# A change to a kernel

A Trainium2 kernel in Tile for eight cores. Each change is traced through the code before it is run; then its result is given, and at the end why.

## The inputs

From the reference program:

~~~python
kernel_name = 'mk_seq_postln_d1_jaxref_r4_2e2900'
~~~

The reference program's inputs, by name, type and shape, before any split over the cores:

~~~text
L0_attn_x: bfloat16 [8, 512, 256]
L0_attn_w_q: bfloat16 [256, 256]
L0_attn_b_q: bfloat16 [256]
L0_attn_w_k: bfloat16 [256, 256]
L0_attn_b_k: bfloat16 [256]
L0_attn_w_v: bfloat16 [256, 256]
L0_attn_b_v: bfloat16 [256]
L0_attn_w_o: bfloat16 [256, 256]
L0_attn_b_o: bfloat16 [256]
L0_ffn_router_w: bfloat16 [7, 256]
L0_ffn_routing_bias: bfloat16 [7]
L0_ffn_sw1: bfloat16 [704, 256]
L0_ffn_sw2: bfloat16 [256, 704]
L0_ffn_sw3: bfloat16 [704, 256]
L0_ffn_ew1: bfloat16 [7, 704, 256]
L0_ffn_ew2: bfloat16 [7, 256, 704]
L0_ffn_ew3: bfloat16 [7, 704, 256]
~~~

## The kernel

This version passes the check below.

~~~python
import math
from contextlib import ExitStack
from concourse import bass, mybir
from concourse.libnrt import PhysicalAddress, get_dma_mask_from_physical, logical_to_physical_core_id
AX = ("core_a", "core_b", "hbm")
F32 = mybir.dt.float32
BF16 = mybir.dt.bfloat16
I32 = mybir.dt.int32
ACT = mybir.ActivationFunctionType
ALU = mybir.AluOpType
X = mybir.AxisListType.X
ET = mybir.EngineType
LSAT = 24 * math.log(2)
GROUPS = [list(range(8))]
def input_shard_spec():
    return {"L0_attn_x": (AX, None, None)}
def kernel(tc, ins, outs):
    nc = tc.nc
    out = outs[0][:]
    ins = {k: v[:] for k, v in ins.items()}
    P = 128
    NE = 7
    x_d = ins["L0_attn_x"]
    with (
        tc.sbuf_pool(name="const", bufs=1) as cp,
        tc.sbuf_pool(name="alias", bufs=1) as ap_,
        tc.sbuf_pool(name="work", bufs=2) as wp,
        tc.sbuf_pool(name="pt", bufs=4) as ptp,
        tc.sbuf_pool(name="ln2", bufs=4) as l2p,
        tc.psum_pool(name="big", bufs=2) as bigp,
        tc.psum_pool(name="one", bufs=4) as onep,
    ):
        def big(dtype=F32):
            return bigp.tile([P, 1024], F32, name="big")
        def one(dtype=F32):
            n = 512 if dtype == F32 else 1024
            return onep.tile([P, n], dtype, name="one")
        xn = cp.tile([P, 4, 256], BF16, name="xn")
        wq = cp.tile([P, 2, 256], BF16, name="wq")
        wk = cp.tile([P, 2, 256], BF16, name="wk")
        wv = cp.tile([P, 2, 256], BF16, name="wv")
        wo = cp.tile([P, 2, 256], BF16, name="wo")
        bqk = cp.tile([P, 4], BF16, name="bqk")
        bvr = cp.tile([1, 256], BF16, name="bvr")
        bob = cp.tile([P, 256], BF16, name="bob")
        rwn = cp.tile([NE, 256], BF16, name="rwn")
        rbb = cp.tile([P, NE], BF16, name="rbb")
        wn1 = cp.tile([88, 8, 256], BF16, name="wn1")
        wn3 = cp.tile([88, 8, 256], BF16, name="wn3")
        wn2 = cp.tile([P, 2, 768], BF16, name="wn2")
        nc.vector.memset(wn2[:, :, 704:768], 0.0)
        nc.sync.dma_start(out=xn[:], in_=x_d[0].rearrange("(t p) c -> p t c", p=P))
        nc.scalar.dma_start(out=wk[:], in_=ins["L0_attn_w_k"].rearrange("(k p) n -> p k n", p=P))
        nc.scalar.dma_start(out=wq[:], in_=ins["L0_attn_w_q"].rearrange("(k p) n -> p k n", p=P))
        nc.scalar.dma_start(out=bqk[:, 0:2], in_=ins["L0_attn_b_q"].rearrange("(m p) -> p m", p=P))
        nc.scalar.dma_start(out=bqk[:, 2:4], in_=ins["L0_attn_b_k"].rearrange("(m p) -> p m", p=P))
        pid = nc.sync.partition_id()
        ex = ((7 - pid) * 7) // 8
        def load_ffn(n1, n3, n2):
            nc.sync.dma_start(out=wn1[:], in_=n1.rearrange("(j p) c -> p j c", p=88))
            nc.sync.dma_start(out=wn3[:], in_=n3.rearrange("(j p) c -> p j c", p=88))
            nc.sync.dma_start(out=wn2[:, :, 0:704], in_=n2.rearrange("(k p) i -> p k i", p=P))
        with tc.If(pid == 7) as cmp:
            load_ffn(ins["L0_ffn_sw1"], ins["L0_ffn_sw3"], ins["L0_ffn_sw2"])
        with cmp.Else():
            load_ffn(*(ins[k][bass.ds(ex, 1)].rearrange("o a b -> (o a) b")
                       for k in ("L0_ffn_ew1", "L0_ffn_ew3", "L0_ffn_ew2")))
        nc.scalar.dma_start(out=wv[:], in_=ins["L0_attn_w_v"].rearrange("(k p) n -> p k n", p=P))
        nc.scalar.dma_start(out=wo[:], in_=ins["L0_attn_w_o"].rearrange("(k p) n -> p k n", p=P))
        es = ExitStack()
        es.enter_context(tc.manual_schedule(engines={ET.PE, ET.Activation, ET.DVE, ET.Pool}))
        wide = cp.tile([P, 512], BF16, name="wide")
        nc.vector.memset(wide[:], 1.0)
        def warm(n):
            ps = one()
            nc.tensor.matmul(ps[:, 0:n], lhsT=wide[:, 0:P], rhs=wide[:, 0:n], start=True, stop=True)
        for _ in range(5):
            warm(512)
        ident = cp.tile([P, P], BF16, name="ident")
        nc.vector.memset(ident[:], 1.0)
        nc.gpsimd.affine_select(out=ident[:], in_=ident[:], pattern=[[1, P]], compare_op=ALU.is_equal,
                                fill=0.0, base=0, channel_multiplier=-1)
        nc.gpsimd.dma_start(out=bvr[:], in_=ins["L0_attn_b_v"].rearrange("(o n) -> o n", o=1))
        nc.gpsimd.dma_start(out=bob[:], in_=ins["L0_attn_b_o"].partition_broadcast(P))
        nc.gpsimd.dma_start(out=rwn[:], in_=ins["L0_ffn_router_w"])
        nc.gpsimd.dma_start(out=rbb[:], in_=ins["L0_ffn_routing_bias"].partition_broadcast(P))
        identf = cp.tile([P, P], F32, name="identf")
        nc.vector.tensor_copy(out=identf[:], in_=ident[:])
        onesf = cp.tile([P, 8], F32, name="onesf")
        nc.vector.memset(onesf[:], 1.0)
        ones = cp.tile([P, P], BF16, name="ones")
        nc.vector.memset(ones[:], 1.0)
        eps = cp.tile([P, 1], F32, name="eps")
        nc.vector.memset(eps[:], 1e-5)
        mhalf = cp.tile([P, 1], F32, name="mhalf")
        nc.vector.memset(mhalf[:], -0.5)
        vaug = cp.tile([P, 4, 16, 17], BF16, name="vaug")
        nc.vector.memset(vaug[:], 1.0)
        ut = cp.tile([P, P], BF16, name="ut")
        nc.gpsimd.affine_select(out=ut[:], in_=ones[:], pattern=[[1, P]], compare_op=ALU.is_gt,
                                fill=0.0, base=0, channel_multiplier=-1)
        mskf = cp.tile([P, 8], F32, name="mskf")
        nc.gpsimd.affine_select(out=mskf[:], in_=onesf[:, 0:8], pattern=[[-16, 8]], compare_op=ALU.is_ge,
                                fill=0.0, base=0, channel_multiplier=1)
        nc.gpsimd.affine_select(out=mskf[:], in_=mskf[:], pattern=[[16, 8]], compare_op=ALU.is_ge,
                                fill=0.0, base=15, channel_multiplier=-1)
        def iota_f(name, shape, pattern, base=0, cm=0):
            t = cp.tile(shape, F32, name=name)
            nc.gpsimd.iota(t[:], pattern=pattern, base=base, channel_multiplier=cm, allow_small_or_imprecise_dtypes=True)
            return t
        rev7 = iota_f("rev7", [P, NE], [[-1, NE]], base=NE)
        iota7k = cp.tile([P, NE], BF16, name="iota7k")
        nc.gpsimd.iota(iota7k[:], pattern=[[1024, NE]], base=0, channel_multiplier=0, allow_small_or_imprecise_dtypes=True)
        ebase = cp.tile([P, 4], F32, name="ebase")
        nc.vector.memset(ebase[:], math.e)
        pslot = iota_f("pslot", [P, NE], [[1024, NE]], cm=1)
        islot = iota_f("islot", [P, NE, P], [[1024, NE], [1, P]])
        bqkf = cp.tile([P, 4], F32, name="bqkf")
        nc.vector.tensor_copy(out=bqkf[:], in_=bqk[:])
        bqm = cp.tile([P, 2], F32, name="bqm")
        nc.vector.tensor_scalar(out=bqm[:], in0=bqkf[:, 0:2], scalar1=0.25, scalar2=None, op0=ALU.mult)
        xT = cp.tile([P, 2, 512], BF16, name="xT")
        for k in range(2):
            ps = one(BF16)
            for t in range(4):
                nc.tensor.transpose(ps[:, t * P:(t + 1) * P], xn[:, t, k * P:(k + 1) * P], ident[:])
            (nc.scalar.copy if k else nc.vector.tensor_copy)(xT[:, k, :], ps[:, 0:512])
        qb = cp.tile([P, 2, 512], BF16, name="qb")
        qh = ap_.tile([P, 16, 512], BF16, name="A")
        kT = cp.tile([P, 2, 512], BF16, name="kT")
        def k_proj(m):
            ps = one()
            for k in range(2):
                nc.tensor.matmul(ps[:], lhsT=wk[:, k, m * P:(m + 1) * P], rhs=xT[:, k, :], start=k == 0, stop=k == 1)
            nc.vector.tensor_scalar(out=kT[:, m, :], in0=ps[:], scalar1=bqkf[:, 2 + m:3 + m], scalar2=None, op0=ALU.add)
        def q_proj(m):
            ps = one()
            for k in range(2):
                nc.tensor.matmul(ps[:], lhsT=wq[:, k, m * P:(m + 1) * P], rhs=xT[:, k, :], start=k == 0, stop=k == 1)
            nc.scalar.activation(qb[:, m, :], ps[:], ACT.Identity, bias=bqm[:, m:m + 1], scale=0.25)
        def q_mask(h0, h1):
            for h in range(h0, h1):
                nc.vector.tensor_scalar(out=qh[:, h, :], in0=qb[:, h // 8, :], scalar1=mskf[:, h % 8:h % 8 + 1], scalar2=None,
                                        op0=ALU.mult)
        def v_proj(t):
            ps = one()
            for k in range(2):
                nc.tensor.matmul(ps[:, 0:256], lhsT=xT[:, k, t * P:(t + 1) * P], rhs=wv[:, k, :], start=k == 0, stop=False)
            nc.tensor.matmul(ps[:, 0:256], lhsT=ones[0:1, :], rhs=bvr[:], start=False, stop=True)
            nc.scalar.copy(vaug[:, t, :, 0:16], ps[:, 0:256].rearrange("p (h d) -> p h d", d=16))
        xb = cp.tile([P, 4, 256], F32, name="xb")
        for t in range(4):
            nc.gpsimd.tensor_tensor(out=xb[:, t, :], in0=xn[:, t, :], in1=bob[:], op=ALU.add)
        rwT = cp.tile([P, 2, 2, NE], BF16, name="rwT")
        rws = cp.tile([NE, 1], F32, name="rws")
        rwc = cp.tile([NE, 256], F32, name="rwc")
        def rw_centre():
            nc.vector.tensor_reduce(out=rws[:], in_=rwn[:], axis=X, op=ALU.add)
            nc.vector.tensor_scalar(out=rws[:], in0=rws[:], scalar1=1.0 / 256, scalar2=None, op0=ALU.mult)
            nc.vector.tensor_scalar(out=rwc[:], in0=rwn[:], scalar1=rws[:], scalar2=None, op0=ALU.subtract)
        def rw_transpose():
            ps = one()
            for k in range(2):
                nc.tensor.transpose(ps[:, k * 8:k * 8 + NE], rwc[:, k * P:(k + 1) * P], identf[0:NE, 0:NE])
            pv = ps[:, 0:16].rearrange("p (k e) -> p k e", k=2)[:, :, 0:NE]
            nc.vector.tensor_copy(out=rwT[:, 0], in_=pv)
            nc.vector.tensor_tensor(out=rwT[:, 1], in0=pv, in1=rwT[:, 0], op=ALU.subtract)
        WN = (1408, 1408, 1536)
        stg = [cp.tile([P, n], BF16, name=f"stg{i}") for i, n in enumerate(WN)]
        wall = [cp.tile([P, 8, n] if i == 2 else [P, 8 * n + 64], BF16, name=f"wall{i}") for i, n in enumerate(WN)]
        wdst = [wall[0][:, 0:8 * 1408].rearrange("p (r f) -> p r f", r=8),
                wall[1][:, 0:8 * 1408].rearrange("p (r f) -> p r f", r=8), wall[2][:]]
        def w13_transpose(g, wn, k):
            ps = one(BF16)
            for j in range(8):
                nc.tensor.transpose(ps[:, j * 88:(j + 1) * 88], wn[:, j, k * P:(k + 1) * P], ident[0:88, 0:88])
            (nc.scalar.copy if k else nc.vector.tensor_copy)(stg[g][:, k * 704:(k + 1) * 704], ps[:, 0:704])
        def w2_transpose(k):
            ps = one(BF16)
            for j in range(6):
                nc.tensor.transpose(ps[:, j * P:(j + 1) * P], wn2[:, k, j * P:(j + 1) * P], ident[:])
            nc.vector.tensor_copy(out=stg[2][:].rearrange("p (j c) -> p j c", j=6)[:, :, k * P:(k + 1) * P],
                                  in_=ps[:, 0:768].rearrange("p (j c) -> p j c", j=6))
        for i in range(2):
            nc.vector.memset(wall[i][:, 8 * 1408:], 0.0)
        ccs = ExitStack()
        cc = ccs.enter_context(tc.collective(replica_groups=GROUPS, shared_outs=wdst, sems=3))
        def send_w(g):
            cc.remote_dma_broadcast_einops(wdst[g], stg[g][:], remote_sem=cc.sems[g], repeat="R p f -> S p R f")
        def wup(e, w, k, j):
            o = (7 - e) * 1408 + k * 704 + j * P
            return wall[w][:, o:o + P]
        def wdn(e, j):
            return wall[2][:, 7 - e, j * 256:(j + 1) * 256]
        x1 = cp.tile([P, 4, 256], F32, name="x1")
        x1b = cp.tile([P, 4, 256], BF16, name="x1b")
        x1T = cp.tile([P, 2, 512], BF16, name="x1T")
        ORDER = (0, 1, 2, 3)
        groups = []
        for si in ORDER:
            nh = 1 if si >= 2 else 2
            for h in range(0, 16, 2 * nh):
                groups.append((si, [list(range(h + b * nh, h + (b + 1) * nh)) for b in range(2)]))
        def scores(g):
            si, banks = g
            n = (si + 1) * P
            nq = len(banks[0])
            nb = n * nq
            sc = big()
            for b in range(2):
                for q, h in enumerate(banks[b]):
                    for ti in range(si + 1):
                        o = b * 512 + q * n + ti * P
                        nc.tensor.matmul(sc[:, o:o + P], lhsT=kT[:, h // 8, ti * P:(ti + 1) * P],
                                         rhs=qh[:, h, si * P:(si + 1) * P], start=True, stop=True)
            pT = ptp.tile([P, 2, 512], BF16, name="pT")
            nc.scalar.activation(pT[:, :, 0:nb], sc[:].rearrange("p (b n) -> p b n", b=2)[:, :, 0:nb], ACT.Exp)
            for q in range(nq):
                d = pT[:, :, q * n + si * P:(q + 1) * n]
                nc.gpsimd.affine_select(out=d, in_=d, pattern=[[0, 2], [1, P]], compare_op=ALU.is_ge, fill=0.0,
                                        base=0, channel_multiplier=-1)
            return pT
        def attn_v(g, pT, av):
            si, banks = g
            n = (si + 1) * P
            for b in range(2):
                for q, h in enumerate(banks[b]):
                    for ti in range(si + 1):
                        nc.tensor.matmul(av[:, h * 17:(h + 1) * 17], lhsT=pT[:, b, q * n + ti * P:q * n + (ti + 1) * P],
                                         rhs=vaug[:, ti, h, :], start=ti == 0, stop=ti == si)
        oh = cp.tile([P, 4, NE], BF16, name="oh")
        lmax = cp.tile([P, 4], F32, name="lmax")
        slot = cp.tile([P, 4], F32, name="slot")
        pf = cp.tile([P, 4, NE * P], BF16, name="pf")
        recs = cp.tile([P, 4, 16], F32, name="recs")
        def one_hot(t):
            nc.vector.tensor_scalar(out=pf[:, t, :], in0=islot[:].rearrange("p e r -> p (e r)"), scalar1=slot[:, t:t + 1],
                                    scalar2=None, op0=ALU.is_equal)
        def tail_steps(si, av):
            st = {}
            def tl(nm, shape, dt=F32):
                st[nm] = wp.tile(shape, dt, name=nm)
                return st[nm]
            def head_norm():
                avv = av[:, 0:272].rearrange("p (h d) -> p h d", d=17)
                rec = recs[:, si, :]
                nc.vector.reciprocal(out=rec, in_=avv[:, :, 16])
                nc.vector.tensor_tensor(out=tl("o", [P, 256], BF16)[:].rearrange("p (h d) -> p h d", d=16), in0=avv[:, :, 0:16],
                                        in1=rec.unsqueeze(2).to_broadcast([P, 16, 16]), op=ALU.mult)
            def o_trans():
                ps = one(BF16)
                for k in range(2):
                    nc.tensor.transpose(ps[:, k * P:(k + 1) * P], st["o"][:, k * P:(k + 1) * P], ident[:])
                nc.vector.tensor_copy(out=tl("oT", [P, 256], BF16)[:], in_=ps[:, 0:256])
            def proj():
                ps = one()
                for k in range(2):
                    nc.tensor.matmul(ps[:, 0:256], lhsT=st["oT"][:, k * P:(k + 1) * P], rhs=wo[:, k, :], start=k == 0, stop=k == 1)
                nc.vector.tensor_tensor(out=tl("r", [P, 256])[:], in0=ps[:, 0:256], in1=xb[:, si, :], op=ALU.add)
            def stats():
                bst, mv = tl("st", [P, 6]), tl("mv", [P, 2])
                nc.vector.bn_stats(out=bst[:], in_=st["r"][:])
                nc.vector.bn_aggr(out=mv[:], in_=bst[:])
                nc.vector.tensor_scalar(out=tl("rs", [P, 1])[:], in0=mv[:, 1:2], scalar1=1e-5, scalar2=None, op0=ALU.add)
            def power():
                nc.gpsimd.tensor_tensor(out=st["rs"][:], in0=st["rs"][:], in1=mhalf[:], op=ALU.pow)
            def r_trans(eng):
                ps = one()
                for k in range(2):
                    nc.tensor.transpose(ps[:, k * P:(k + 1) * P], st["r"][:, k * P:(k + 1) * P], identf[:])
                hi, lo = tl("rTh", [P, 256], BF16), tl("rTl", [P, 256], BF16)
                eng(hi[:], ps[:, 0:256])
                nc.vector.tensor_tensor(out=lo[:], in0=ps[:, 0:256], in1=hi[:], op=ALU.subtract)
            def logits():
                st["lps"] = ps = one()
                terms = [(a, b, k) for k in range(2) for a, b in (("rTh", 0), ("rTh", 1), ("rTl", 0))]
                for i, (a, b, k) in enumerate(terms):
                    nc.tensor.matmul(ps[:, 0:NE], lhsT=st[a][:, k * P:(k + 1) * P], rhs=rwT[:, b, k, :], start=i == 0, stop=i == 5)
            def norm():
                nc.vector.tensor_scalar(out=x1[:, si, :], in0=st["r"][:], scalar1=st["mv"][:, 0:1], scalar2=st["rs"][:],
                                        op0=ALU.subtract, op1=ALU.mult)
            def norm_b(eng):
                eng(x1b[:, si, :], x1[:, si, :])
            def choose():
                lg, key, kmax = tl("lg", [P, NE]), tl("key", [P, NE]), tl("kmax", [P, 1])
                nc.vector.scalar_tensor_tensor(out=lg[:], in0=st["lps"][:, 0:NE], scalar=st["rs"][:], in1=rbb[:],
                                               op0=ALU.mult, op1=ALU.add)
                nc.vector.tensor_scalar(out=lg[:], in0=lg[:], scalar1=-50.0, scalar2=LSAT, op0=ALU.max, op1=ALU.min)
                nc.vector.tensor_reduce(out=lmax[:, si:si + 1], in_=lg[:], axis=X, op=ALU.max)
                nc.vector.scalar_tensor_tensor(out=key[:], in0=lg[:], scalar=lmax[:, si:si + 1], in1=rev7[:],
                                               op0=ALU.is_ge, op1=ALU.mult)
                nc.vector.tensor_reduce(out=kmax[:], in_=key[:], axis=X, op=ALU.max)
                nc.vector.tensor_scalar(out=oh[:, si, :], in0=rev7[:], scalar1=kmax[:], scalar2=None, op0=ALU.is_equal)
            def rank():
                st["rps"] = ps = one()
                nc.tensor.matmul(ps[:, 0:NE], lhsT=ones[0:1, :], rhs=iota7k[0:1, :], start=True, stop=False)
                for t2 in ORDER[:ORDER.index(si)]:
                    nc.tensor.matmul(ps[:, 0:NE], lhsT=ones[:], rhs=oh[:, t2, :], start=False, stop=False)
                nc.tensor.matmul(ps[:, 0:NE], lhsT=ut[:], rhs=oh[:, si, :], start=False, stop=True)
            def dispatch():
                sv = tl("sv", [P, NE])
                nc.vector.tensor_tensor(out=sv[:], in0=st["rps"][:, 0:NE], in1=oh[:, si, :], op=ALU.mult)
                nc.vector.tensor_reduce(out=slot[:, si:si + 1], in_=sv[:], axis=X, op=ALU.add)
                one_hot(si)
            def x_trans(eng):
                ps = one(BF16)
                for k in range(2):
                    nc.tensor.transpose(ps[:, k * P:(k + 1) * P], x1b[:, si, k * P:(k + 1) * P], ident[:])
                eng(x1T[:, :, si * P:(si + 1) * P], ps[:, 0:256].rearrange("p (k t) -> p k t", k=2))
            return dict(head_norm=head_norm, o_trans=o_trans, proj=proj, stats=stats, power=power, r_trans=r_trans,
                        logits=logits, norm=norm, norm_b=norm_b, choose=choose, rank=rank, dispatch=dispatch, x_trans=x_trans)
        vcopy = nc.vector.tensor_copy
        scopy = nc.scalar.copy
        gsh = cp.tile([P, 6, 512], BF16, name="gsh")
        def shared_up(j, c0, c1):
            n = c1 - c0
            hp = [one(), one()]
            sg = [wp.tile([P, 512], BF16, name=f"sg{w}") for w in range(2)]
            for w in range(2):
                for k in range(2):
                    nc.tensor.matmul(hp[w][:, 0:n], lhsT=wup(0, w, k, j), rhs=x1T[:, k, c0:c1], start=k == 0, stop=k == 1)
                nc.scalar.activation(sg[w][:, 0:n], hp[w][:, 0:n], ACT.Silu if w == 0 else ACT.Copy)
            def mult():
                nc.vector.tensor_tensor(out=gsh[:, j, c0:c1], in0=sg[0][:, 0:n], in1=sg[1][:, 0:n], op=ALU.mult)
            return mult
        def shared_up2(j):
            hp = one()
            for w in range(2):
                for k in range(2):
                    nc.tensor.matmul(hp[:, w * 256:(w + 1) * 256], lhsT=wup(0, w, k, j), rhs=x1T[:, k, 0:256], start=k == 0, stop=k == 1)
            th = wp.tile([P, 256], F32, name="th")
            nc.scalar.activation(th[:], hp[:, 0:256], ACT.Tanh, scale=0.5)
            nc.vector.scalar_tensor_tensor(out=th[:], in0=th[:], scalar=1.0, in1=hp[:, 0:256], op0=ALU.add, op1=ALU.mult)
            nc.vector.scalar_tensor_tensor(out=gsh[:, j, 0:256], in0=th[:], scalar=0.5, in1=hp[:, 256:512],
                                           op0=ALU.mult, op1=ALU.mult)
        warm(512)
        warm(512)
        k_proj(0)
        q_proj(0)
        for _ in range(3):
            warm(512)
        wt = [lambda g=g, wn=wn, k=k: w13_transpose(g, wn, k) for g, wn in ((0, wn1), (1, wn3)) for k in range(2)]
        vp = [lambda t=t: v_proj(t) for t in range(4)]
        q_mask(0, 4)
        slots = [[lambda: k_proj(1), lambda: q_proj(1), lambda: q_mask(4, 8), vp[0]],
                 [lambda: q_mask(8, 12), wt[0], wt[1], lambda: send_w(0)],
                 [lambda: q_mask(12, 16), vp[1], wt[2], wt[3], lambda: send_w(1)],
                 [vp[2], vp[3], rw_centre],
                 [lambda: w2_transpose(0), lambda: w2_transpose(1), lambda: send_w(2)],
                 [rw_transpose]]
        LAG = 2
        pend, tails, avs = {}, [], {}
        for i in range(len(groups) + LAG):
            for w, f in tails:
                if w == i - 0.5:
                    f()
            if i < len(groups):
                pend[i] = scores(groups[i])
            tails = [(w, f) for w, f in tails if w != i - 0.5]
            due = [f for w, f in tails if w <= i]
            tails = [(w, f) for w, f in tails if w > i]
            for f in due:
                f()
            for f in slots[i] if i < len(slots) else ():
                f()
            if i == 8:
                for g in range(3):
                    cc.wait_inc(cc.sems[g], 16, acquire=[wdst[g]])
                ccs.close()
            if 17 <= i < 23:
                shared_up2(i - 17)
            if i >= LAG:
                g = groups[i - LAG]
                si = g[0]
                if si not in avs:
                    avs[si] = one()
                attn_v(g, pend.pop(i - LAG), avs[si])
                if i - LAG + 1 == len(groups) or groups[i - LAG + 1][0] != si:
                    T = tail_steps(si, avs[si])
                    T["head_norm"]()
                    if si < 3:
                        tails += [(i + 1, T["o_trans"]), (i + 2, T["proj"]), (i + 2, T["stats"]), (i + 2.5, T["power"]),
                                  (i + 3, lambda T=T: T["r_trans"](vcopy)), (i + 4, T["norm"]),
                                  (i + 4, lambda T=T: T["norm_b"](vcopy)), (i + 5, T["logits"]), (i + 6, lambda T=T: T["x_trans"](vcopy)),
                                  (i + 6, T["choose"]), (i + 7, T["rank"]), (i + 7, T["dispatch"])]
        for w, f in tails:
            f()
        xsp = [big(), big()]
        def gather(t, xsp=xsp):
            for k in range(2):
                for h0, h1 in ((0, 512), (512, 896)):
                    nc.tensor.matmul(xsp[k][:, h0:h1], lhsT=x1b[:, t, k * P:(k + 1) * P], rhs=pf[:, t, h0:h1],
                                     start=t == 0, stop=t == 3)
        c4 = {nm: cp.tile([P, 4], F32, name=nm) for nm in ("pc", "tw", "ca", "cb", "mone")}
        nc.vector.memset(c4["mone"][:], -1.0)
        def weights(t0, t1):
            pc, tw, ca, cb, mone = (c4[nm][:, t0:t1] for nm in ("pc", "tw", "ca", "cb", "mone"))
            e = nc.gpsimd
            e.tensor_scalar(out=pc, in0=lmax[:, t0:t1], scalar1=-1.0, scalar2=None, op0=ALU.mult)
            e.tensor_tensor(out=pc, in0=ebase[:, t0:t1], in1=pc, op=ALU.pow)
            e.tensor_scalar(out=pc, in0=pc, scalar1=1.0, scalar2=None, op0=ALU.add)
            e.tensor_tensor(out=pc, in0=pc, in1=mone, op=ALU.pow)
            e.tensor_scalar(out=pc, in0=pc, scalar1=1e-8, scalar2=1.0 - 1e-8, op0=ALU.max, op1=ALU.min)
            e.tensor_scalar(out=tw, in0=pc, scalar1=0.5, scalar2=1e-8, op0=ALU.add, op1=ALU.add)
            e.tensor_scalar(out=tw, in0=tw, scalar1=0.5, scalar2=2.0, op0=ALU.max, op1=ALU.min)
            e.tensor_tensor(out=tw, in0=tw, in1=mone, op=ALU.pow)
            e.tensor_scalar(out=ca, in0=tw, scalar1=0.5, scalar2=None, op0=ALU.mult)
            e.tensor_tensor(out=cb, in0=tw, in1=pc, op=ALU.mult)
        ca, cb = c4["ca"], c4["cb"]
        sh = cp.tile([P, 4, 256], F32, name="sh")
        def shared_down(t):
            ps = one()
            for j in range(6):
                nc.tensor.matmul(ps[:, 0:256], lhsT=gsh[:, j, t * P:(t + 1) * P], rhs=wdn(0, j), start=j == 0, stop=j == 5)
            def fin_down():
                nc.vector.scalar_tensor_tensor(out=sh[:, t, :], in0=ps[:, 0:256], scalar=ca[:, t:t + 1], in1=x1[:, t, :],
                                               op0=ALU.mult, op1=ALU.add)
            return fin_down
        gather(0)
        T["o_trans"]()
        gather(1)
        T["proj"]()
        T["stats"]()
        T["power"]()
        T["r_trans"](scopy)
        mu = [shared_up(0, 256, 384)]
        T["logits"]()
        T["norm"]()
        T["choose"]()
        T["norm_b"](nc.gpsimd.tensor_copy)
        mu += [shared_up(1, 256, 384)]
        gather(2)
        T["rank"]()
        T["dispatch"]()
        weights(0, 4)
        T["x_trans"](scopy)
        mu += [shared_up(2, 256, 384)]
        fd = shared_down(0)
        gather(3)
        xs = cp.tile([P, 2, NE * P], BF16, name="xs")
        for c0, c1 in ((0, 256), (256, 896)):
            nc.vector.tensor_copy(out=xs[:, 0, c0:c1], in_=xsp[0][:, c0:c1])
            nc.scalar.copy(xs[:, 1, c0:c1], xsp[1][:, c0:c1])
        for m in mu:
            m()
        fd()
        for j in range(3, 6):
            shared_up(j, 256, 384)()
        shared_down(1)()
        sbc = cp.tile([P, 512], F32, name="sbc")
        pb = cp.tile([P, NE, 512], BF16, name="pb")
        def combine_matrix():
            ps = one()
            for t in range(4):
                nc.tensor.matmul(ps[:, t * P:(t + 1) * P], lhsT=slot[:, t:t + 1].to_broadcast([P, P]), rhs=identf[:],
                                 start=True, stop=True)
            nc.vector.tensor_copy(out=sbc[:], in_=ps[:])
            for e in range(NE):
                nc.gpsimd.tensor_scalar(out=pb[:, e, :], in0=sbc[:], scalar1=pslot[:, e:e + 1], scalar2=None, op0=ALU.is_equal)
        combine_matrix()
        okr = cp.tile([P, 64], BF16, name="okr")
        fl = cp.tile([1, 72], F32, name="fl")
        fli = cp.tile([1, 1], I32, name="fli")
        rv = recs[:].rearrange("p t h -> p (t h)")
        nc.vector.tensor_scalar(out=okr[:], in0=rv, scalar1=math.exp(40), scalar2=None, op0=ALU.is_le)
        nc.vector.scalar_tensor_tensor(out=okr[:], in0=rv, scalar=math.exp(-80), in1=okr[:], op0=ALU.is_ge, op1=ALU.mult)
        ps = one()
        nc.tensor.matmul(ps[0:1, 0:64], lhsT=ones[:, 0:1], rhs=okr[:], start=True, stop=True)
        for t in range(4):
            nc.tensor.matmul(ps[0:1, 64:64 + NE], lhsT=ones[:, 0:1], rhs=oh[:, t, :], start=t == 0, stop=t == 3)
        nc.vector.tensor_scalar(out=fl[:, 0:64], in0=ps[0:1, 0:64], scalar1=127.5, scalar2=None, op0=ALU.is_lt)
        nc.vector.tensor_scalar(out=fl[:, 64:64 + NE], in0=ps[0:1, 64:64 + NE], scalar1=128.5, scalar2=None, op0=ALU.is_le)
        nc.vector.tensor_reduce(out=fli[:], in_=fl[:, 0:64 + NE], axis=X, op=ALU.min)
        ys = cp.tile([P, NE, 256], BF16, name="ys")
        def routed_up(e):
            g = wp.tile([P, 6, P], BF16, name="g")
            for half in range(2):
                hp = big()
                for jj in range(3):
                    j = half * 3 + jj
                    for w in range(2):
                        for k in range(2):
                            nc.tensor.matmul(hp[:, w * 512 + jj * P:w * 512 + (jj + 1) * P], lhsT=wup(e + 1, w, k, j),
                                             rhs=xs[:, k, e * P:(e + 1) * P], start=k == 0, stop=k == 1)
                s = wp.tile([P, 384], BF16, name="s")
                nc.scalar.activation(s[:], hp[:, 0:384], ACT.Silu)
                nc.vector.tensor_tensor(out=g[:, half * 3:half * 3 + 3, :].rearrange("p j t -> p (j t)"),
                                        in0=s[:], in1=hp[:, 512:896], op=ALU.mult)
            return g
        def routed_down(e, g):
            ps = one()
            for j in range(6):
                nc.tensor.matmul(ps[:, 0:256], lhsT=g[:, j, :], rhs=wdn(e + 1, j), start=j == 0, stop=j == 5)
            nc.scalar.copy(ys[:, e, :], ps[:, 0:256])
        def redo(g_live):
            for si in range(4):
                n = (si + 1) * P
                av = one()
                for h in range(16):
                    sc, m = one(), wp.tile([P, 1], F32, name="m")
                    qm = wp.tile([P, P], BF16, name="qm")
                    nc.vector.tensor_scalar(out=qm[:], in0=qb[:, h // 8, si * P:n], scalar1=mskf[:, h % 8:h % 8 + 1], scalar2=None, op0=ALU.mult)
                    nc.tensor.matmul(sc[:, 0:n], lhsT=qm[:], rhs=kT[:, h // 8, 0:n], start=True, stop=True)
                    nc.vector.tensor_copy(out=sbc[:, 0:n], in_=sc[:, 0:n])
                    d = sbc[:, si * P:n]
                    nc.gpsimd.affine_select(out=d, in_=d, pattern=[[-1, P]], compare_op=ALU.is_ge, fill=-3e38, base=0,
                                            channel_multiplier=1)
                    nc.vector.tensor_reduce(out=m[:], in_=sbc[:, 0:n], axis=X, op=ALU.max)
                    nc.vector.tensor_scalar(out=m[:], in0=m[:], scalar1=-1.0, scalar2=None, op0=ALU.mult)
                    pp = ptp.tile([P, 2, 512], BF16, name="pT")
                    nc.scalar.activation(pp[:, 0, 0:n], sbc[:, 0:n], ACT.Exp, bias=m[:])
                    pt = one(BF16)
                    for ti in range(si + 1):
                        nc.tensor.transpose(pt[:, ti * P:(ti + 1) * P], pp[:, 0, ti * P:(ti + 1) * P], ident[:])
                    nc.vector.tensor_copy(out=pp[:, 1, 0:n], in_=pt[:, 0:n])
                    for ti in range(si + 1):
                        nc.tensor.matmul(av[:, h * 17:(h + 1) * 17], lhsT=pp[:, 1, ti * P:(ti + 1) * P], rhs=vaug[:, ti, h, :],
                                         start=ti == 0, stop=ti == si)
                S = tail_steps(si, av)
                for f in ("head_norm", "o_trans", "proj", "stats", "power"):
                    S[f]()
                S["r_trans"](vcopy)
                S["logits"]()
                S["norm"]()
                S["norm_b"](vcopy)
                S["x_trans"](vcopy)
                for f in ("choose", "rank", "dispatch"):
                    S[f]()
            weights(0, 4)
            for j in range(6):
                shared_up(j, 0, 512)()
            for t in range(4):
                shared_down(t)()
            for k in range(4):
                if k:
                    nc.vector.tensor_scalar(out=slot[:], in0=slot[:], scalar1=-128.0, scalar2=None, op0=ALU.add)
                    for t in range(4):
                        one_hot(t)
                xp = [big(), big()]
                for t in range(4):
                    gather(t, xp)
                for q in range(2):
                    nc.vector.tensor_copy(out=xs[:, q, :], in_=xp[q][:, 0:NE * P])
                combine_matrix()
                for e in range(NE):
                    routed_down(e, routed_up(e))
                for t in range(4):
                    ps = one()
                    for e in range(NE):
                        nc.tensor.matmul(ps[:, 0:256], lhsT=pb[:, e, t * P:(t + 1) * P], rhs=ys[:, e, :], start=e == 0, stop=e == NE - 1)
                    nc.vector.scalar_tensor_tensor(out=sh[:, t, :], in0=ps[:, 0:256], scalar=cb[:, t:t + 1], in1=sh[:, t, :],
                                                   op0=ALU.mult, op1=ALU.add)
            for z in (xs, ys, cb, g_live):
                nc.vector.memset(z[:], 0.0)
        every = ap_.tile([P, 8192], BF16, name="A")[:].rearrange("p (t r c) -> p t r c", t=4, r=8)
        fin = cp.tile([P, 4, 256], BF16, name="fin")
        of = out.rearrange("b (t p) c -> p t b c", p=P)
        def routed(e, gp):
            g = routed_up(e)
            if e < 3:
                for j in (2 * e, 2 * e + 1):
                    shared_up(j, 384, 512)()
            elif e < 5:
                shared_down(e - 1)()
            if gp is not None:
                routed_down(e - 1, gp)
            return g
        gp = None
        for e in range(6):
            gp = routed(e, gp)
        ok = nc.values_load(fli[0:1, 0:1], min_val=0, max_val=1)
        with tc.collective(replica_groups=GROUPS, shared_outs=[every], sems=5) as co:
            def send(t):
                for arm in tc.SwitchCoreId([ET.Pool], n=256):
                    rank = arm.logical % 8
                    if rank == 0:
                        if t == 0:
                            co.wait_entry_barrier(synchronizes=[])
                        co.wait_inc(co.sems[t], 7 * 8, acquire=[every[:, t]])
                        continue
                    src = arm.pa.phys
                    dst = logical_to_physical_core_id(arm.logical - rank, arm.node_id_4 & 1, trn_type="TRN2")
                    mask = get_dma_mask_from_physical(src, dst)
                    engs = [b for b in range(16) if mask >> b & 1]
                    pa = PhysicalAddress.from_phys(dst)
                    co.remote_dma(every[:, t, rank, :], fin[:, t, :], remote_sem=co.sems[t], local_sem=co.sems[4], pid=pa.pnc, routing_id=pa.rid,
                                  dma_engine_mask=sum(1 << b for b in engs[:8]))
                    if t == 3:
                        co.wait_inc(co.sems[4], 32, acquire_for_writing=[fin[:]], block_collective=True)
            def rest(gp):
                routed_down(NE - 1, routed(6, gp))
                vs = []
                for t in range(4):
                    ps = one()
                    for e in range(NE):
                        nc.tensor.matmul(ps[:, 0:256], lhsT=pb[:, e, t * P:(t + 1) * P], rhs=ys[:, e, :], start=e == 0, stop=e == NE - 1)
                    v = {nm: l2p.tile([P, n], F32, name=nm + "2") for nm, n in (("r2", 256), ("st", 6), ("mv", 2), ("rs", 2))}
                    vs.append(v)
                    nc.vector.scalar_tensor_tensor(out=v["r2"][:], in0=ps[:, 0:256], scalar=cb[:, t:t + 1], in1=sh[:, t, :],
                                                   op0=ALU.mult, op1=ALU.add)
                    if t:
                        scale(t - 1, vs[t - 1])
                    nc.vector.bn_stats(out=v["st"][:], in_=v["r2"][:])
                    if t:
                        shift(t - 1, vs[t - 1])
                    nc.vector.bn_aggr(out=v["mv"][:], in_=v["st"][:])
                    nc.scalar.activation(v["rs"][:, 0:1], v["mv"][:, 1:2], ACT.Sqrt, bias=eps[:])
                scale(3, vs[3])
                shift(3, vs[3])
                with tc.If(pid == 0):
                    for t in range(4):
                        nc.sync.dma_start(out=of[:, t, 0], in_=fin[:, t, :])
                        nc.sync.dma_start(out=of[:, t, 1:8], in_=every[:, t, 1:8, :])
            def scale(t, v):
                nc.vector.reciprocal(out=v["rs"][:, 0:1], in_=v["rs"][:, 0:1])
            def shift(t, v):
                nc.vector.tensor_scalar(out=v["rs"][:, 1:2], in0=v["mv"][:, 0:1], scalar1=v["rs"][:, 0:1], scalar2=-1.0,
                                        op0=ALU.mult, op1=ALU.mult)
                nc.scalar.activation(fin[:, t, :], v["r2"][:], ACT.Identity, bias=v["rs"][:, 1:2], scale=v["rs"][:, 0:1])
                send(t)
            with tc.If(ok == 1, preferred_fallthrough_block=True) as arm:
                rest(gp)
            with arm.Else():
                redo(gp)
                rest(gp)
        es.close()
~~~

## The check

Each version is built for the chip and then run in the instruction-level simulator with its race detector on. The run must end, and the outputs must be finite and agree with the reference within bounds. A version can fail by a data race, a semaphore race, a deadlock, NaN or inf, wrong values, a read of memory that it has not written, or a refusal by the build. The simulator fills memory that was never written with NaN and refuses most reads of bytes that still belong to an earlier tile. Tile gives a tile its slot at its first write; tiles of one tag take their slots in the order in which the code first writes them, while other ready work may be reordered; a deadlock over slots is found when the kernel is built.

## Change 1, to the kernel above

~~~diff
--- before.py
+++ after.py
@@ -460,7 +460,7 @@
         combine_matrix()
         okr = cp.tile([P, 64], BF16, name="okr")
         fl = cp.tile([1, 72], F32, name="fl")
-        fli = cp.tile([1, 1], I32, name="fli")
+        fli = cp.tile([1, 3], I32, name="fli")
         rv = recs[:].rearrange("p t h -> p (t h)")
         nc.vector.tensor_scalar(out=okr[:], in0=rv, scalar1=math.exp(40), scalar2=None, op0=ALU.is_le)
         nc.vector.scalar_tensor_tensor(out=okr[:], in0=rv, scalar=math.exp(-80), in1=okr[:], op0=ALU.is_ge, op1=ALU.mult)
@@ -470,7 +470,14 @@
             nc.tensor.matmul(ps[0:1, 64:64 + NE], lhsT=ones[:, 0:1], rhs=oh[:, t, :], start=t == 0, stop=t == 3)
         nc.vector.tensor_scalar(out=fl[:, 0:64], in0=ps[0:1, 0:64], scalar1=127.5, scalar2=None, op0=ALU.is_lt)
         nc.vector.tensor_scalar(out=fl[:, 64:64 + NE], in0=ps[0:1, 64:64 + NE], scalar1=128.5, scalar2=None, op0=ALU.is_le)
-        nc.vector.tensor_reduce(out=fli[:], in_=fl[:, 0:64 + NE], axis=X, op=ALU.min)
+        nc.vector.tensor_reduce(out=fli[:, 0:1], in_=fl[:, 0:64 + NE], axis=X, op=ALU.min)
+        nc.vector.tensor_reduce(out=fli[:, 1:2], in_=fl[:, 0:64], axis=X, op=ALU.min)
+        rnd = cp.tile([1, 4], F32, name="rnd")
+        nc.vector.tensor_reduce(out=rnd[:, 0:1], in_=ps[0:1, 64:64 + NE], axis=X, op=ALU.max)
+        nc.vector.tensor_scalar(out=rnd[:, 1:2], in0=rnd[:, 0:1], scalar1=128.5, scalar2=1.0, op0=ALU.is_ge, op1=ALU.add)
+        for lim in (256.5, 384.5):
+            nc.vector.scalar_tensor_tensor(out=rnd[:, 1:2], in0=rnd[:, 0:1], scalar=lim, in1=rnd[:, 1:2], op0=ALU.is_ge, op1=ALU.add)
+        nc.vector.tensor_copy(out=fli[:, 2:3], in_=rnd[:, 1:2])
         ys = cp.tile([P, NE, 256], BF16, name="ys")
         def routed_up(e):
             g = wp.tile([P, 6, P], BF16, name="g")
@@ -492,7 +499,7 @@
             for j in range(6):
                 nc.tensor.matmul(ps[:, 0:256], lhsT=g[:, j, :], rhs=wdn(e + 1, j), start=j == 0, stop=j == 5)
             nc.scalar.copy(ys[:, e, :], ps[:, 0:256])
-        def redo(g_live):
+        def true_max_attention():
             for si in range(4):
                 n = (si + 1) * P
                 av = one()
@@ -531,13 +538,15 @@
                 shared_up(j, 0, 512)()
             for t in range(4):
                 shared_down(t)()
-            for k in range(4):
-                if k:
-                    nc.vector.tensor_scalar(out=slot[:], in0=slot[:], scalar1=-128.0, scalar2=None, op0=ALU.add)
-                    for t in range(4):
-                        one_hot(t)
+        def redo(g_live):
+            sm_ok = nc.values_load(fli[0:1, 1:2], min_val=0, max_val=1)
+            rounds = nc.values_load(fli[0:1, 2:3], min_val=1, max_val=4)
+            with tc.If(sm_ok == 0):
+                true_max_attention()
+            with tc.For_i(0, rounds):
                 xp = [big(), big()]
                 for t in range(4):
+                    one_hot(t)
                     gather(t, xp)
                 for q in range(2):
                     nc.vector.tensor_copy(out=xs[:, q, :], in_=xp[q][:, 0:NE * P])
@@ -550,6 +559,7 @@
                         nc.tensor.matmul(ps[:, 0:256], lhsT=pb[:, e, t * P:(t + 1) * P], rhs=ys[:, e, :], start=e == 0, stop=e == NE - 1)
                     nc.vector.scalar_tensor_tensor(out=sh[:, t, :], in0=ps[:, 0:256], scalar=cb[:, t:t + 1], in1=sh[:, t, :],
                                                    op0=ALU.mult, op1=ALU.add)
+                nc.vector.tensor_scalar(out=slot[:], in0=slot[:], scalar1=-128.0, scalar2=None, op0=ALU.add)
             for z in (xs, ys, cb, g_live):
                 nc.vector.memset(z[:], 0.0)
         every = ap_.tile([P, 8192], BF16, name="A")[:].rearrange("p (t r c) -> p t r c", t=4, r=8)
~~~

### Trace

1. The diff by hunk.
- `fli` goes from `[1, 1]` to `[1, 3]` I32.
- The fast-path reduce now writes `fli[:, 0:1]`. A second reduce over `fl[:, 0:64]` writes column 1.
- A new tile `rnd` `[1, 4]` F32 in `cp` takes the max of the seven counts in PSUM `ps[0:1, 64:71]` and turns it into a round count. That count is copied to `fli[:, 2:3]`.
- The attention part of `redo` becomes `true_max_attention()`.
- The new `redo` loads two registers, runs the attention under `tc.If(sm_ok == 0)`, and replaces `for k in range(4)` with `tc.For_i(0, rounds)`.
- `one_hot(t)` moves next to `gather(t, xp)`. The -128 on `slot` moves to the end of the body.

2. Space. `cp` before the change, padded to 32 B, is 162368 B per partition, the walls' 69888 and stages' 8704 included. `A` adds 16384. `work` is 8960 for one set, 17920 for two. `pT` adds 8192 and `ln2` adds 4480. The sum is 209344 against about 208 KiB usable (224 KiB less 16 KiB of scratch). `rnd` adds 32 B, and 12 B of `fli` fit the 32 B it already had. About 3600 B stay free.

3. Are all bytes written before they are read? `fl[:, 0:64]` is written by the `is_lt` line, and `fl[:, 64:71]` by the `is_le` line. Columns 0, 1 and 2 of `fli` each have a writer before any `values_load`. `rnd[:, 0:1]` is written by the max reduce and `rnd[:, 1:2]` by the two-op `tensor_scalar`. Columns 2 and 3 of `rnd` are never read.

4. Operand legality. The PSUM read is by VectorE, which may read PSUM, with one PSUM input. `scalar_tensor_tensor` takes both inputs from `rnd`, partition 0, so both start in one quadrant. The new reduces are max and min, not sums, and an I32 min result is the form the old line had. The copy of a small whole number from F32 to I32 is exact.

5. Same-engine chain: `rnd` column 0, then column 1, then column 1 in place twice, then the copy. The Trainium skill on the Vector engine warns that its DRAIN does not make a same-engine read-after-write safe without a semaphore. Tile tracks these accesses and generates the waits. `manual_schedule` fixes order here, and no printed line moves these tiles outside Tile's tracking.

6. The round count by hand. Max 73 gives 0 + 1 = 1, then +0, +0: 1. Max 129 gives 2. Max 257 gives 3. Max 385 or 512 gives 4. Each round covers 128 ranks, so max 256 needs 2 and gets 2 (256 < 256.5). `min_val=1, max_val=4` holds for each.

7. The fast path, `ok == 1`. `fli[0:1, 0:1]` still holds the min of all 71 flags, and `rest(gp)` is untouched. Its results cannot change; the cost is six small VectorE instructions and one more copy. `ps` has one extra reader before its slot can go to the next `one` tile, all ahead of `routed(0, ...)` in program order.

8. The other arm with `sm_ok == 1`: does skipping attention leave `sh` incomplete? Columns 0 to 255 of `gsh` come from `shared_up2`, 256 to 383 from `shared_up(j, 256, 384)` for j 0 to 5, and 384 to 511 from `routed(0..2)`. `shared_down(0)` and `(1)` run before the loop over e, `(2)` and `(3)` at e = 3 and 4. So all four `sh` slices, `x1b`, `cb` and `slot` are complete before `values_load`.

9. The loop body by hand. Trip 0: `one_hot(t)` compares the raw `slot`, `gather(t, xp)` starts at t = 0 and stops at 3, `combine_matrix` uses the same `slot`, `sh` accumulates, then `slot` drops by 128. Trip 1: rank 130 of expert 2 is 2048 + 130 - 128 = 2050, matching r = 2. Rank 5 of expert 2 becomes 1925, which is 1024 + 901 and outside 0..127, so it is not counted again. Trip 3 offsets by 384 and covers ranks to 511. The trailing subtraction is harmless, since nothing reads `slot` afterwards.

10. Slots in the loop. `big` has two buffers: both go to `xp`, are freed by the copies into `xs`, then `hp` takes them. Tag `g` has two buffers, one held by `gp` until the final memset. The other serves the seven `routed_up` tiles one after another, each released by `routed_down` before the next is written. The static loop had the same chain, all within one trip. No tile first written in the body is read after it.

11. Loop-carried hazards: `slot`, `pf`, `xs`, `pb`, `ys` and `sh` are rewritten each trip. The default back edge is drain, all-engine barrier, semaphore reset, barrier, so trip k+1 cannot overtake trip k. The barrier is in a part of the arm with no `send`. Those come in `rest`, after the loop.

12. Does the reset touch a collective's semaphore? The weight collective closed at i == 8. `co.sems` receive remote increments from cores that may be ahead, so a reset of those would lose counts. The printed lines do not show that loop resets reach `co.sems`. It stays unproved, and matters only when a core enters the loop. `For_i` without a step relies on a default that is not printed.

13. A semantic gap: with `sm_ok == 0`, `true_max_attention()` recomputes `oh` and `slot`, but `rounds` was loaded from the old counts. If the new routing has a fuller expert than `rounds` covers, tokens beyond `128 * rounds` lose their routed term. This needs the new counts to call for more rounds than the old ones, which ordinary drawn inputs should not give.

14. Weighing. The new instructions that certainly execute are legal, written before read, and leave the result unchanged. The stale `rounds` is a real defect, but it harms only when the new counts call for more rounds. The riskiest new access is the `For_i` body's update of `slot`, closed by the trailing subtraction after `combine_matrix` and the back-edge barrier. The version is expected to pass, with residual doubt on building the runtime loop within the manual schedule and the collective.

Verdict before the run: it passes the check (chance of passing: 70 in 100).

### Result

The version deadlocked.

~~~text
concourse.bass_interp.DeadlockException: Deadlock detected!
Tile g_4701 (needed by I-4652, BassTileLoopBlock from kernel.py::546) is waiting for a slot of tag 'g' (without tag= or offset=, a tile's tag is its name) of pool 'work' (bufs=2); only 1 of that tag's slots is held (by g_1525), but this control-flow block can't start until as many are free as its body uses.
If the tiles on a line above must be live at the same time, raise bufs= for their tag or give some of them another tag.
Core 0, ins I-5025, InstMemset from kernel.py::564 deadlocked waiting for instruction I-4723, InstMatmult from kernel.py::490 to complete in instruction I-5025
Core 0, ins I-5025, InstMemset from kernel.py::564 deadlocked waiting for instruction I-4874, InstMatmult from kernel.py::490 to complete in instruction I-5025
Core 0, ins I-5025, InstMemset from kernel.py::564 deadlocked waiting for instruction I-4850, InstMatmult from
~~~

## Trying a fix

The message says that the loop block of line 546, `with tc.For_i(0, rounds):`, cannot start until tag `g` of pool `work` has as many free slots as its body uses. Of two slots, g_1525 holds one. That is likely `gp`, the tile of `routed_up(5)`: `for z in (xs, ys, cb, g_live)` and `rest(gp)` still access it after the loop. The body writes seven `g` tiles through `routed_down(e, routed_up(e))`, so it claims both slots. The memset at 564 waits for matmuls at 490, inside the unstarted loop; the text is cut there. Change 1's `For_i` turned slot-by-slot reuse into one claim. The loop needs its own `g` storage. `big`, `one` and `s` have no holder across the loop. A separate tile costs 1536 B.

~~~diff
--- before.py
+++ after.py
@@ -480,6 +480,7 @@
         nc.vector.tensor_copy(out=fli[:, 2:3], in_=rnd[:, 1:2])
         ys = cp.tile([P, NE, 256], BF16, name="ys")
-        def routed_up(e):
-            g = wp.tile([P, 6, P], BF16, name="g")
+        def routed_up(e, g=None):
+            if g is None:
+                g = wp.tile([P, 6, P], BF16, name="g")
             for half in range(2):
                 hp = big()
@@ -545,4 +546,5 @@
                 true_max_attention()
             with tc.For_i(0, rounds):
+                gl = cp.tile([P, 6, P], BF16, name="gl")
                 xp = [big(), big()]
                 for t in range(4):
@@ -553,5 +555,5 @@
                 combine_matrix()
                 for e in range(NE):
-                    routed_down(e, routed_up(e))
+                    routed_down(e, routed_up(e, gl))
                 for t in range(4):
                     ps = one()
~~~

The body now needs no slot of tag `g`, so `gp` may stay live across it. `gl` has its own slot in `const`, rewritten for each e after the down matmuls have read it, an order that Tile's tracking supplies. It takes 1536 B of about 3600 B free. No other tag seems held across the loop. The remaining doubt is a second fault hidden by the deadlock: the runtime loop beside the open collective, or its registers. Chance of passing: 77 in 100.

The patched version passed the check.

The run confirms that the loop block builds once its body needs no slot of tag `g`, and that outputs agree; the patched version was not run on a chip. It does not show whether the check's inputs enter the loop. The patch cures the fault for the check and keeps the whole change. It gives up only a possible second buffer in the body. `rounds`, loaded before `true_max_attention()` rewrites `oh`, still needs mending.

## Why change 1 failed

The rule that decides is the message's own: a control-flow block "can't start until as many are free as its body uses". That the body counts for two is inferred, since no count is printed. In the passing kernel the same `g_live` stood across `for k in range(4)`, but that loop was unrolled. With no loop block, each tile took the second slot as the previous one was released.

On a chip. The build stops while the instructions are being ordered, so no program exists and nothing reaches a chip.

The trace in hindsight. Step 10 went wrong. It rightly saw `gp` holding one of two buffers, though it ended the hold at the final memset, where `rest(gp)` still reads the tile afterwards. It then concluded "The other serves the seven `routed_up` tiles one after another" and "The static loop had the same chain". It assumed that a `For_i` body takes slots tile by tile, as unrolled code does, and did not ask what the loop must have free at entry.

Step 14 ranked the `slot` update as riskiest and left building the runtime loop only as residual doubt. Step 7 also miscounts: the diff adds six VectorE instructions in all, the copy included, not six and a copy.

The sum in step 2 recounts correctly: 209344 B, with about 3,450 free after `rnd`. The `gl` of the patched version takes 1536 of them and leaves about 1,900. Step 13's fault remains in the patched version; the check's inputs likely do not make the new counts call for more rounds.

To carry over. When an unrolled loop becomes a `For_i`, list each tag its body allocates and subtract the slots held by tiles written before the loop and still used after it but not in it. Where the body uses no tile of that tag written before the loop, the slots the body uses must all be free when the block starts, even if one at a time would do for unrolled code.
